# A change to a kernel

A Trainium2 kernel in raw Bass. Each change is traced through the code before it is run; then its result is given, and at the end why.

## The inputs

The reference program's inputs, by name, type and shape:

~~~text
x: float32 [2, 1024, 256]
ctx_1024: float32 [2, 77, 256]
fside_1x16xSxS2_0: float32 [1, 16, 1024, 77]
mask_Bx1x1xS2_ff0: float32 [2, 1, 1, 77]
L0_attn_Wq: float32 [256, 256]
L0_attn_Wk: float32 [256, 256]
L0_attn_Wv: float32 [256, 256]
L0_attn_Wff: float32 [256, 256]
L0_attn_bff: float32 [256]
L0_xattn_Wq: float32 [256, 1024]
L0_xattn_Wk: float32 [256, 1024]
L0_xattn_Wv: float32 [256, 1024]
L0_xattn_Wo: float32 [1024, 256]
L0_xattn_bo: float32 [256]
L0_ffn_ln_g: float32 [256]
L0_ffn_ln_b: float32 [256]
L0_ffn_attn_w: float32 [256, 256]
L0_ffn_attn_b: float32 [256]
L0_ffn_gate_w: float32 [256, 8]
L0_ffn_w1: float32 [8, 256, 1024]
L0_ffn_b1: float32 [8, 1024]
L0_ffn_w2: float32 [8, 1024, 256]
L0_ffn_b2: float32 [8, 256]
L0_ffn_next_w: float32 [256, 256]
L0_ffn_next_b: float32 [256]
L1_attn_adj_rows: int32 [32768]
L1_attn_adj_cols: int32 [32768]
L1_attn_adj_vals: float32 [32768]
L1_attn_wq: float32 [256, 64]
L1_attn_wk: float32 [256, 64]
L1_attn_wv_w: float32 [256, 256]
L1_attn_wv_b: float32 [256]
L1_attn_qkv_w: float32 [256, 1536]
L1_attn_out_w: float32 [512, 256]
L1_attn_out_b: float32 [256]
L1_attn_conv_w: float32 [8, 1, 33, 1]
L1_xattn_Wq: float32 [256, 1024]
L1_xattn_Wk: float32 [256, 1024]
L1_xattn_Wv: float32 [256, 1024]
L1_xattn_Wo: float32 [1024, 256]
L1_ffn_Wg: float32 [8, 256, 256]
L1_ffn_Wu: float32 [8, 256, 256]
L1_ffn_Wd: float32 [8, 256, 256]
L1_ffn_Wr: float32 [256, 8]
L1_ffn_temperature: float32 [1]
~~~

## The kernel

This version passes the check below. Parts that the changes do not touch are left out, as marked.

~~~python
from contextlib import ExitStack
import numpy as np
import concourse.bass as bass
from concourse import mybir
F32 = mybir.dt.float32
F32R = mybir.dt.float32r
BF16 = mybir.dt.bfloat16
I32 = mybir.dt.int32
ALU = mybir.AluOpType
ACT = mybir.ActivationFunctionType
AX = mybir.AxisListType.X
class Signal:
    def __init__(self, sem, raised=0):
        self.sem, self.raised, self.base, self.step = sem, raised, raised, 1
    def up(self):
        self.raised += self.step
        return self.sem, self.step
    def take(self, step):
        self.base, self.step = self.raised, step
# ... lines 20 to 26 left out
    def wait_ge(self, signal, n):
        self.wait_value(signal, signal.base + n * signal.step)
# ... lines 29 to 32 left out
    def step(self, ins, signal=None):
        signal = signal or self.order
        ins.then_inc(*signal.up())
        self.wait_ge(signal, signal.count)
# ... lines 37 to 39 left out
class Kernel:
# ... lines 41 to 49 left out
    def lasting(self, step=1):
        return self.idle.pop(0).take(step)
    def semaphore_for(self, step=1):
# ... lines 53 to 55 left out
    def signals(self, n, step=1):
        return [self.semaphore_for(step) for _ in range(n)]
    def landing(self):
        return self.semaphore_for(16)
# ... lines 60 to 73 left out
    def sb(self, c, name, shape, dt=F32):
        return c.enter_context(self.nc.sbuf_tensor(name, shape, dt))
def mm(pe, o, l, r, first=True, last=True):
    return pe.e.matmul(o, l, r, start=first, stop=last, skip_group_check=True)
# ... lines 78 to 93 left out
    for job in jobs:
        n[job[0]] = out[job] = n.get(job[0], 0) + 1
    return out
class Edges:
# ... lines 98 to 101 left out
        self.K = K
        nc, sb = K.nc, K.sb
# ... lines 104 to 158 left out
        ins = ts(v, self.PL[:, 2:3], self.PL[:, 0:1], 64.0, None, ALU.is_lt, None)
# ... lines 160 to 164 left out
        ins = ts(v, self.PL[:, 2:3], self.PL[:, 2:3], 2.0 ** 100, None, ALU.mult, None)
# ... lines 166 to 183 left out
        ins = ts(v, self.GP[:, 1:2], self.PL[:, 0:1], -log4, 95 * log4, ALU.mult, ALU.add)
# ... lines 185 to 189 left out
    def edges_sp(self, sp):
        A = self.K.A
# ... lines 192 to 248 left out
        for _ in range(n):
# ... lines 250 to 259 left out
def transposed(K, pe, src, k, bk, done):
    pe.e.transpose(K.bank(bk)[:, 0:128], src[:, k, 0:128], K.ident[:, :])
    pe.e.transpose(K.bank(bk)[:, 128:256], src[:, k, 128:256], K.ident[:, :]).then_inc(*done.up())
def halves(ap):
    return ap.rearrange("p (c n) -> p c n", c=2)
# ... lines 265 to 275 left out
def stats_dve(K, v, var_dve, sd_act, before):
    SA = K.SA
    for i in range(16):
        before(i)
        ins = v.e.bn_stats(SA[:, i, 0:6], K.X[:, i, :])
    v.step(ins)
    for i in range(16):
        ins = v.e.bn_aggr(SA[:, i, 6:8], SA[:, i, 0:6])
    ins.then_inc(*var_dve.up())
    v.wait_ge(sd_act, var_dve.count)
    v.step(v.e.reciprocal(SA[:, :, 8], SA[:, :, 9]))
def stats_act(K, s, n, var_dve, sd_act):
    s.wait_ge(var_dve, n)
    s.e.activation(K.SA[:, :, 9], K.SA[:, :, 7], ACT.Sqrt, bias=K.epsc[:, 0:1]).then_inc(*sd_act.up())
def standard(K, v, i, dst):
    return v.e.tensor_scalar(dst, K.X[:, i, :], K.SA[:, i, 6:7], K.SA[:, i, 8:9], ALU.subtract, ALU.mult)
def stage_a(K, block):
    A, X, XT, ident, bank = K.A, K.X, K.XT, K.ident, K.bank
    pe, v, s, g, sp = K.pe, K.dve, K.act, K.pool, K.sp
    c = ExitStack()
    sb = K.sb
# ... lines 297 to 310 left out
    WV = sb(c, "a_WV", [128, 2, 256])
# ... lines 312 to 328 left out
    xt_pe, xt_act, prep_pe, prep_act, prep_dve, prepv_pe, prepv_act = K.signals(7)
    smax_pe, smax_dve, mrow_dve, mrow_pe, mt_act, st_pe, st_act, pv_pe = K.signals(8)
    cx_in, ct_pe, ct_act = K.landing(), K.semaphore_for(), K.semaphore_for()
    ou_act, sel_pe, rb_dve, rq_dve, out_pe, out_dve, var_dve, sd_act, norm_done, xn_pe, xn_act = K.signals(11)
# ... lines 333 to 335 left out
    def schedule():
# ... lines 337 to 376 left out
        step = 4
# ... lines 378 to 437 left out
    jobs = list(schedule())
    nth = numbered(jobs)
    place, couples, singles = {("edges",): 7}, 0, 0
    for job in jobs:
        if job[0] in ("s", "out") or job[:3] == ("prep", 0, 0) or job == ("scale", 15):
            place[job] = 2 * (couples % 2)
            couples += 1
        elif job[0] in ("st", "xt", "prep", "prep_v", "turn", "ctx", "m") or job[0] == "sums":
# ... lines 446 to 448 left out
    for job in jobs:
# ... lines 450 to 456 left out
    def tensor(_):
# ... lines 458 to 461 left out
        for job in jobs:
# ... lines 463 to 569 left out
            elif kind == "turn":
                i, = a
                bank_free(bk)
                pe.wait_ge(norm_done, i + 1)
                transposed(K, pe, X, i, bk, xn_pe)
                free[bk] = (xn_act, i + 1)
    def vector(_):
# ... lines 577 to 586 left out
        for job in jobs:
            kind, *a = job
            bk = place.get(job)
            if kind == "prep":
                b, gi, half, which = a
                H, L = HL[2 * which], HL[2 * which + 1]
# ... lines 593 to 617 left out
            elif kind == "recip":
# ... lines 619 to 622 left out
                v.e.reciprocal(RQ[:, :], SQ[:, :]).then_inc(*rq_dve.up())
# ... lines 624 to 633 left out
            elif kind == "out":
# ... lines 635 to 642 left out
                if t in (7, 11, 15):
                    ins.then_inc(*var_dve.up())
            elif kind == "root":
                r, = a
                v.wait_ge(sd_act, r + 1)
                v.step(v.e.reciprocal(K.SA[:, ROOTS[r], 8], K.SA[:, ROOTS[r], 9]))
            elif kind == "norm":
                t, = a
                standard(K, v, t, X[:, t, :]).then_inc(*norm_done.up())
# ... lines 652 to 657 left out
        S, parts = ((QS, (0, 1, 0)), (KS, (2, 2, 3)))[part % 2]
# ... lines 659 to 661 left out
    def scalar(_):
        s.wait_ge(eps_pool, 1)
        for job in jobs:
            kind, *a = job
            bk = place.get(job)
            if kind in ("xt", "turn"):
                i, = a
                s.wait_ge(xt_pe if kind == "xt" else xn_pe, i + 1)
# ... lines 670 to 672 left out
                s.e.copy(XT[:, :, i * 128:i * 128 + 128], halves(bank(bk)[:, 0:256])).then_inc(
                    *(xt_act if kind == "xt" else xn_act).up())
            elif kind == "prep":
# ... lines 676 to 680 left out
                s.e.copy(HL[2 * which][:, cols], bank(bk)).then_inc(*prep_act.up())
            elif kind == "ctx":
                b, = a
                s.wait_ge(ct_pe, b + 1)
                s.e.copy(K.CT[:, :, 77 * b:77 * b + 77], halves(bank(bk)[:, 0:154])).then_inc(*ct_act.up())
# ... lines 686 to 692 left out
            elif kind == "prep_v":
# ... lines 694 to 698 left out
                s.e.copy(VA[:, kt, :, 0:16], bank(bk)[:, 0:256].rearrange("p (h d) -> p h d", d=16)).then_inc(*prepv_act.up())
# ... lines 700 to 712 left out
            elif kind == "m":
# ... lines 714 to 717 left out
                s.e.copy(MT[:, u % 2, :], bank(bk)[0:16, 0:128]).then_inc(*mt_act.up())
            elif kind == "turn_ou":
# ... lines 720 to 724 left out
                s.e.copy(OU[u % 2][:, :], bank(7)).then_inc(*ou_act.up())
            elif kind == "root":
                r, = a
                s.wait_ge(var_dve, r + 1)
                s.e.activation(K.SA[:, ROOTS[r], 9], K.SA[:, ROOTS[r], 7], ACT.Sqrt,
                               bias=K.epsc[:, 0:1]).then_inc(*sd_act.up())
    def gpsimd(_):
        g.step(g.e.memset(ident[:, :], 0.0))
        g.step(g.e.affine_select(out=ident[:, :], in_=ident[:, :], compare_op=ALU.not_equal, fill=1.0, base=0,
                                 pattern=[[-1, 128]], channel_multiplier=1), ident_pool)
# ... lines 735 to 741 left out
        g.step(g.e.affine_select(out=sel[:, :].rearrange("p (a b) -> p a b", a=4),
                                 in_=sel[:, :].rearrange("p (a b) -> p a b", a=4),
                                 compare_op=ALU.not_equal, fill=1.0, base=-16, pattern=[[-32, 4], [0, 32]],
                                 channel_multiplier=1), sel_pool)
        for job in jobs:
# ... lines 747 to 756 left out
            elif kind == "bias":
                t, = a
                g.wait_ge(bf_in, 1)
                g.wait_ge(xt_pe, t + 1)
# ... lines 761 to 784 left out
        for job in jobs:
# ... lines 786 to 842 left out
    def __init__(self, K, WQ, WK, WV=None, WO=None):
# ... lines 844 to 846 left out
        if which in "qk":
# ... lines 848 to 853 left out
def stage_ctx(K, block, pre, scale, W, first):
    A, X, XT, CT, bank = K.A, K.X, K.XT, K.CT, K.bank
# ... lines 856 to 858 left out
    sb = K.sb
# ... lines 860 to 885 left out
    wo_pe, y_dve, yb_dve, bm_pool, xt_pe, xt_act, var_dve, sd_act = K.signals(8)
# ... lines 887 to 891 left out
    def schedule():
        if not first:
            for q in range(3):
                yield "vt", q
            for q in range(4):
                yield "u", 0, q
        for q in range(3):
            yield "k", q
        for q in range(4):
            yield "wt", q
        for k in range(2):
            for q in range(3):
                yield "m", k, q
        for i in range(16 + lag):
            if i < 16:
                yield "scores", i
            if i == 0 and first:
                for q in range(3):
                    yield "vt", q
                for q in range(4):
                    yield "u", 0, q
            if 1 <= i < 17:
                yield "turn", i - 1
            if i < 16:
                yield "exp", i
                yield "soft", i
            if i < 2:
                yield "u", 1, 2 * i
                yield "u", 1, 2 * i + 1
            if 2 <= i < 18:
                yield "out", i - 2
                if not first and i % 4 == 1:
                    yield "norm", (i - 2) // 4
            if i >= lag:
                yield "xt", i - lag
    jobs = list(schedule())
    nth = numbered(jobs)
    place, n = {}, 0
    for job in jobs:
        if job[0] in ("k", "wt", "vt"):
# ... lines 932 to 941 left out
    def tensor(_):
# ... lines 943 to 947 left out
        for job in jobs:
# ... lines 949 to 1025 left out
            elif kind == "out":
# ... lines 1027 to 1032 left out
                ins.then_inc(*wo_pe.up())
# ... lines 1034 to 1052 left out
    def vector(_):
        K.behind(v)
        for job in jobs:
# ... lines 1056 to 1076 left out
            elif kind == "scores":
# ... lines 1078 to 1091 left out
                else:
# ... lines 1093 to 1097 left out
                    v.e.reduce_max(m, ss[:, :, :], AX, negate=True).then_inc(*max_dve.up())
# ... lines 1099 to 1107 left out
            elif kind == "out":
                i, = a
                v.wait_ge(wo_pe, i + 1)
                ps = bank(6)[:, 0:256]
                if first:
                    y = YY[:, i % 4, :]
                    if i > 3:
                        v.wait_ge(xt_pe, i - 3)
                    tt(v, y, ps, X[:, i, :], ALU.add).then_inc(*y_dve.up())
                    v.wait_ge(y_dve, i + 1)
                    v.wait_ge(bo_in, 1)
                    tt(v, y, y, K.ZB[:, :], ALU.add).then_inc(*yb_dve.up())
                else:
                    tt(v, kept(i), ps, X[:, i, :], ALU.add).then_inc(*y_dve.up())
                    v.wait_ge(y_dve, i + 1)
                    v.step(v.e.bn_stats(st8[:, i % 8, 0:6], kept(i)))
                    ins = v.e.bn_aggr(st8[:, i % 8, 6:8], st8[:, i % 8, 0:6])
                    if i % 4 == 3:
                        ins.then_inc(*var_dve.up())
            elif kind == "norm":
                q, = a
                four = slice(4 * (q % 2), 4 * (q % 2) + 4)
                v.wait_ge(sd_act, q + 1)
# ... lines 1131 to 1134 left out
    def scalar(_):
        K.behind(s)
        for job in jobs:
# ... lines 1138 to 1145 left out
            elif kind == "wt" and a[0] % 2:
                q, = a
                s.wait_ge(wt_pe, q + 1)
                s.e.copy(turned(q), bank(bk)).then_inc(*wt_act.up())
            elif kind == "m":
                k, q = a
                s.wait_ge(m_pe, nth[job])
                s.e.copy(*moved(k, q, 1, bk)).then_inc(*m_act.up())
            elif kind == "u":
# ... lines 1155 to 1157 left out
                s.e.copy(*united(nth[job] - 1, 1, bk)).then_inc(*u_act.up())
# ... lines 1159 to 1170 left out
            elif kind == "turn":
                i, = a
                if i > 1:
                    s.wait_ge(wo_pe, i - 1)
                for q in range(2):
                    s.wait_ge(turn_pe, 3 * i + q + 1)
                    s.e.copy(PT[:, i % 2, 4 * q:4 * q + 4, :],
                             bank(3 + q).rearrange("p (a n) -> p a n", n=128)).then_inc(*turn_act.up())
                s.wait_ge(turn_pe, 3 * i + 3)
                s.e.copy(PT[:, i % 2, 8, :], bank(5)[:, 0:128]).then_inc(*turn_act.up())
                s.e.copy(PT[0:80, i % 2, 9, :], bank(5)[0:80, 128:256]).then_inc(*turn_act.up())
            elif kind == "xt":
                i, = a
                s.wait_ge(xt_pe, i + 1)
                s.e.copy(XT[:, :, i * 128:i * 128 + 128], halves(bank(7)[:, 0:256])).then_inc(*xt_act.up())
            elif kind == "norm":
                q, = a
                four = slice(4 * (q % 2), 4 * (q % 2) + 4)
                s.wait_ge(var_dve, q + 1)
                s.e.activation(st8[:, four, 9], st8[:, four, 7], ACT.Sqrt, bias=K.epsc[:, 0:1]).then_inc(*sd_act.up())
    def gpsimd(_):
        K.behind(g)
        for job in jobs:
            kind, *a = job
            if kind == "out" and first:
                E.send(g, 3)
            elif kind == "scores" and not first:
# ... lines 1198 to 1204 left out
    def sync(_):
        def bias(*tiles):
            for i in tiles:
# ... lines 1208 to 1210 left out
        if first:
# ... lines 1212 to 1214 left out
        else:
            dma(sp, MB[:, :, :], A["mask_Bx1x1xS2_ff0"].rearrange("b o u s -> (o u) b s").broadcast_to(
                [128, 2, 77])).then_inc(*mask_in.up())
            bias(0, 1)
        for job in jobs:
            kind, *a = job
            if kind == "u":
# ... lines 1222 to 1226 left out
                if q == 3:
# ... lines 1228 to 1231 left out
                    if not first:
                        bias(*((4, 5, 6, 7) if b else (2, 3)))
    K.run(block, tensor, vector, scalar, gpsimd, sync)
    c.close()
def stage_c(K, block):
    A, X, XT, ident, bank = K.A, K.X, K.XT, K.ident, K.bank
# ... lines 1238 to 1240 left out
    sb = K.sb
# ... lines 1242 to 1252 left out
    SR = sb(c, "c_SR", [128, 512])
    SQ = sb(c, "c_SQ", [128, 8])
    RQ = sb(c, "c_RQ", [128, 8])
    RB = [sb(c, f"c_RB{i}", [128, 512]) for i in range(2)]
    W0 = K.W0
    MX = sb(c, "c_MX", [128, 2, 2, 4, 2])
    MM = sb(c, "c_MM", [128, 8])
    MT = sb(c, "c_MT", [8, 2, 128], F32R)
    mdram = K.nc.dram_tensor("c_m", [2, 8, 128], F32R, kind="Internal").ap()
    sdram = K.nc.dram_tensor("c_s", [2, 512], F32, kind="Internal").ap()
    rdram = K.nc.dram_tensor("c_r", [128, 8], F32, kind="Internal").ap()
    m_out = [K.landing() for _ in range(2)]
    m_in = [K.landing() for _ in range(2)]
    s_out, s_in, r_out, r_in = [K.landing() for _ in range(4)]
    fill_pool = K.semaphore_for()
    k_pe, kh_act, kl_dve, q_pe, qh_act, ql_dve = K.signals(6)
    smax_pe, smax_dve, mrow_dve, mrow_pe, mt_dve = K.signals(5)
    st_pe, st_act, pv_pe, acc_dve, acc_pool, sum_pe, sr_act, rq_dve, rb_dve, ou_act, ot_pool = K.signals(11)
    xv_pe, xv_act, v_pe, v_act, v_dve = K.signals(5)
    wo_pe, wo_dve, var_dve, sd_act, norm_done, xt_pe, xt_act = K.signals(7)
    W = 32
    def direct(w):
        return w % 16 == 15
    def schedule():
        yield "prep_k", 0, 0
        yield "prep_q", 0
        yield "prep_k", 0, 1
        yield "prep_q", 1
        for b in range(2):
            yield "turn_x", b, 0
            for kt in range(8):
                if kt < 7:
                    yield "turn_x", b, kt + 1
                yield "prep_v", b, kt
                if kt < 6:
                    yield "send", 2
                if b == 0:
                    yield "s", 0, kt
                    if kt >= 4:
                        yield "s", 1, kt - 4
# ... lines 1293 to 1295 left out
            else:
# ... lines 1297 to 1300 left out
                yield "root", 0
            for w in range(16 * b, 16 * b + 16):
                first = w == 16 * b
                for n in range(8):
# ... lines 1305 to 1311 left out
                    if n == 0 and not first:
                        yield "acc", w - 1, 7
                    if w in (16, 17) and n % 2 == 0:
                        yield "norm", 4 * (w - 16) + n // 2
                    if w in (17, 18) and n % 2 == 0:
                        yield "turn", 4 * (w - 17) + n // 2
                    if n == 1 and not first and w - 2 >= 16 * b:
                        yield "recip", w - 2
                    if n == 4 and not first and w - 2 >= 16 * b:
# ... lines 1321 to 1323 left out
                    ahead = w + 1 if n < 4 else w + 2
                    if ahead < W:
                        yield "s", ahead, (n + 3) % 8
# ... lines 1327 to 1332 left out
                    elif not first:
                        yield "pv", w - 1, 6
                        yield "turn_ou", w - 1
                    if n == 5 and not first:
                        yield "sum", w - 1
                    if ahead < W:
                        yield "s", ahead, (n + 4) % 8
                    if n == 3 and w + 1 < W:
                        yield "row", w + 1
                    if n == 7 and not first:
# ... lines 1343 to 1353 left out
        for i in range(12):
            if i < 8:
                yield "out", 8 + i
            if i in (3, 7):
                yield "root", 1 + i // 4
            if i >= 4:
                yield "norm", 4 + i
                yield "turn", 4 + i
    ROOTS = (slice(0, 8), slice(8, 12), slice(12, 16))
    def turn_bank(t):
        return 7 if t < 8 else 6 + t % 2
    jobs = list(schedule())
    nth = numbered(jobs)
# ... lines 1367 to 1370 left out
    def tensor(_):
# ... lines 1372 to 1376 left out
        for job in jobs:
            kind, *a = job
            if kind == "prep_k":
# ... lines 1380 to 1384 left out
                mm(pe, bank(7), W0.WK[1][:, p * 128:p * 128 + 128], XT[:, 1, src], False, True).then_inc(*k_pe.up())
                free[7] = (kl_dve, nth[job])
            elif kind == "prep_q":
# ... lines 1388 to 1393 left out
                mm(pe, bank(7), W0.WQ[1][:, p * 128:p * 128 + 128], XT[:, 1, src], False, True).then_inc(*q_pe.up())
# ... lines 1395 to 1408 left out
            elif kind == "m":
# ... lines 1410 to 1412 left out
                pe.e.transpose(bank(7)[0:8, 0:128], MM[:, :], ident[:, :]).then_inc(*mrow_pe.up())
# ... lines 1414 to 1471 left out
            elif kind == "out":
# ... lines 1473 to 1478 left out
                ins.then_inc(*wo_pe.up())
                free[bk] = (wo_dve, t + 1)
            elif kind == "turn":
# ... lines 1482 to 1484 left out
                pe.wait_ge(norm_done, t + 1)
                transposed(K, pe, X, t, bk, xt_pe)
                free[bk] = (xt_act, t + 1)
    def vector(_):
        K.behind(v)
        for job in jobs:
            kind, *a = job
            if kind == "prep_k":
                P, half = a
                cols = slice(half * 512, half * 512 + 512)
# ... lines 1495 to 1500 left out
            elif kind == "s":
# ... lines 1502 to 1504 left out
                v.e.reduce_max(MX[:, w % 2, :, qt, kh], bank(0, 2).rearrange("p (h n) -> p h n", h=2), AX,
# ... lines 1506 to 1525 left out
            elif kind == "sum" and direct(a[0]):
# ... lines 1527 to 1529 left out
                v.e.reciprocal(RB[w % 2][:, :], bank(7)).then_inc(*rb_dve.up())
            elif kind == "recip":
# ... lines 1532 to 1535 left out
                v.e.reciprocal(RQ[:, :], SQ[:, :]).then_inc(*rq_dve.up())
# ... lines 1537 to 1540 left out
                    v.wait_ge(pv_pe, 64)
                v.e.tensor_copy(VV[:, kt, 512:1024], bank(3 + 2 * (kt % 2))).then_inc(*v_dve.up())
            elif kind == "out":
                t, = a
                v.wait_ge(wo_pe, t + 1)
                tt(v, X[:, t, :], bank(2 + t % 4)[:, 0:256], X[:, t, :], ALU.add).then_inc(*wo_dve.up())
                v.wait_ge(wo_dve, t + 1)
                v.step(tt(v, X[:, t, :], X[:, t, :], K.ZB[:, :], ALU.add))
                v.step(v.e.bn_stats(K.SA[:, t, 0:6], X[:, t, :]))
                ins = v.e.bn_aggr(K.SA[:, t, 6:8], K.SA[:, t, 0:6])
                if t in (7, 11, 15):
                    ins.then_inc(*var_dve.up())
            elif kind == "root":
                r, = a
                v.wait_ge(sd_act, r + 1)
                v.step(v.e.reciprocal(K.SA[:, ROOTS[r], 8], K.SA[:, ROOTS[r], 9]))
# ... lines 1557 to 1562 stand in the diff
            kind, *a = job
            if kind == "prep_k":
                P, half = a
                cols = slice(half * 512, half * 512 + 512)
                s.wait_ge(k_pe, nth[job])
                if P > 1:
                    s.wait_ge(st_pe, 16 * (P - 1))
                s.e.copy(KH[P % 2][:, cols], bank(7)).then_inc(*kh_act.up())
            elif kind == "prep_q":
                w, = a
                s.wait_ge(q_pe, w + 1)
                if w > 2:
                    s.wait_ge(st_pe, 8 * (w - 2))
                s.e.copy(QH[w % 3][:, :], bank(7)).then_inc(*qh_act.up())
            elif kind == "st":
                w, kt = a
# ... lines 1579 to 1585 left out
            elif kind == "turn_ou":
# ... lines 1587 to 1590 left out
                if b:
                    s.wait_ge(wo_pe, 8)
                s.e.copy(OT[:, p, qh * 512:qh * 512 + 512], bank(6)).then_inc(*ou_act.up())
            elif kind == "sum" and not direct(a[0]):
# ... lines 1595 to 1598 left out
                s.e.copy(SR[:, :], bank(7)).then_inc(*sr_act.up())
            elif kind == "turn_x":
# ... lines 1601 to 1604 left out
                s.e.copy(halves(K.LS[:, kt % 4, :]), halves(bank(6 + kt % 2)[:, 0:256])).then_inc(*xv_act.up())
            elif kind == "prep_v":
# ... lines 1607 to 1610 left out
                s.e.copy(VV[:, kt, 0:512], bank(2 + 2 * (kt % 2))).then_inc(*v_act.up())
            elif kind == "root":
                r, = a
                s.wait_ge(var_dve, r + 1)
                s.e.activation(K.SA[:, ROOTS[r], 9], K.SA[:, ROOTS[r], 7], ACT.Sqrt,
                               bias=K.epsc[:, 0:1]).then_inc(*sd_act.up())
            elif kind == "turn":
                t, = a
                s.wait_ge(xt_pe, t + 1)
                s.e.copy(XT[:, :, t * 128:t * 128 + 128], halves(bank(turn_bank(t))[:, 0:256])).then_inc(*xt_act.up())
    def gpsimd(_):
# ... lines 1622 to 1625 left out
        for job in jobs:
# ... lines 1627 to 1646 left out
    def sync(_):
# ... lines 1648 to 1650 left out
        for job in jobs:
# ... lines 1652 to 1683 left out
                            [64, 512])).then_inc(*r_in.up())
    K.run(block, tensor, vector, scalar, gpsimd, sync)
    c.close()
def row(K, name, n=256):
    return K.A[name].rearrange("(o d) -> o d", o=1).broadcast_to([128, n])
def stage_f(K, block):
    A, X, XT, bank = K.A, K.X, K.XT, K.bank
    pe, v, s, g, sp = K.pe, K.dve, K.act, K.pool, K.sp
    c = ExitStack()
    sb = K.sb
    GT = sb(c, "f_GT", [128, 2, 2048])
    AW = sb(c, "f_AW", [128, 2, 256])
    NW = sb(c, "f_NW", [128, 2, 256])
    AB = sb(c, "f_AB", [128, 256])
    NBB = sb(c, "f_NB", [128, 256])
    W1 = [sb(c, f"f_W1{i}", [128, 2, 1024]) for i in range(2)]
# ... lines 1700 to 1729 stand in the diff
                if t > 1:
# ... lines 1731 to 1815 stand in the diff
                v.wait_ge(o_pe, n + 1)
                v.wait_ge(gt_pe, 16)
                if m:
                    v.wait_ge(sum_dve, n)
                elif e > 3:
                    v.wait_ge(sum_dve, 2 * (e - 3))
# ... lines 1822 to 1866 stand in the diff
    def sync(_):
        K.behind(sp)
        def load(name, W, landed):
            dma(sp, W, A[name].rearrange("(c p) n -> p c n", p=128)).then_inc(*landed.up())
        load("L0_ffn_attn_w", AW[:, :, :], aw_in)
        dma(sp, CR[0:64, :], A["L0_ffn_b1"].rearrange("e (f p) -> (e f) p", p=128)).then_inc(*cr_in.up())
        dma(sp, CR[64:80, :], A["L0_ffn_b2"].rearrange("e (f p) -> (e f) p", p=128)).then_inc(*cr_in.up())
        dma(sp, CR[80:82, :], A["L0_ffn_ln_g"].rearrange("(f p) -> f p", p=128)).then_inc(*cr_in.up())
        dma(sp, CR[82:84, :], A["L0_ffn_ln_b"].rearrange("(f p) -> f p", p=128)).then_inc(*cr_in.up())
        dma(sp, AB[:, :], row(K, "L0_ffn_attn_b")).then_inc(*rows_in.up())
        dma(sp, NBB[:, :], row(K, "L0_ffn_next_b")).then_inc(*rows_in.up())
        for e in range(8):
            if e > 1:
                sp.wait_ge(y_pe, 2 * (e - 1))
            dma(sp, W1[e % 2][:, :, :], A["L0_ffn_w1"][e].rearrange("(c p) n -> p c n", p=128)).then_inc(*w1_in[e % 2].up())
            dma(sp, W2[e % 2][:, :, :], A["L0_ffn_w2"][e].rearrange("(c p) n -> p c n", p=128)).then_inc(*w2_in[e % 2].up())
            if e == 1:
                load("L0_ffn_next_w", NW[:, :, :], nw_in)
            if e == 3:
                K.ahead.load(sp, A, ahead_in)
    K.run(block, tensor, vector, scalar, gpsimd, sync)
    c.close()
class Ahead:
    def __init__(self, K, c):
        sb = K.sb
# ... lines 1892 to 1898 left out
        self.XL = sb(c, "d_XL", [128, 2, 128])
        self.K = K
# ... lines 1901 to 1908 left out
def stage_d(K, block, W1, tiles):
    A, X, XT, bank = K.A, K.X, K.XT, K.bank
    pe, v, s, g, sp = K.pe, K.dve, K.act, K.pool, K.sp
    adj = K.edges.adj
    H = K.ahead
    WA, WOUT, WVW, WQK, TT, VBB, OBB, XL = [t[:, :, :] for t in (H.WA, H.WOUT, H.WVW, H.WQK, H.TT)] + [
        H.VBB[:, :], H.OBB[:, :], H.XL[:, :, :]]
    c = ExitStack()
    sb = K.sb
# ... lines 1918 to 1928 left out
    M = {n: sb(c2, "d_" + n, [128, 4, 64]) for n in ("AT", "z", "zT", "xzT", "t", "I4", "W3", "W2")}
# ... lines 1930 to 1933 left out
    s3 = sb(c2, "d_s3", [128, 4, 3])
    s1 = sb(c2, "d_s1", [128, 2, 3, 8])
# ... lines 1936 to 1938 left out
    WQ, WK, WV, WO = tiles
# ... lines 1940 to 1945 left out
    aj_in = [K.landing() for _ in range(8)]
    wt_pe, wt_act, wt_dve, l_pe, l_act, lb_dve, fill_pool, i4_dve, bo_pool = K.signals(9)
    a2_pe, a2s_dve, a2e_act, a2_dve, col_pe, rm_dve, rmt_pe, inv_dve, sc_pe, sc_dve, at_pe, at_dve, z0_dve = K.signals(13)
    xz_pe, xzT_pe, xzT_act, t7_dve, p15_pe, t15_dve, p13_pe, t13_dve, z_pe, zT_pe, z_dve, zT_act = K.signals(12)
    v_pe, v_act, m_pe, m_act, b_pe, b_dve = K.signals(6)
    r3_pe, m3_dve, e3_act, r3_dve, t3_pe, t3_act, w3_pe, w3_dve = K.signals(8)
    r1_pe, s1_dve, e1_act, p1_dve, t1_pe, a1_act, w2_pe, w2_dve = K.signals(8)
    o_pe, o_act, o_dve, e_pe, eb_dve, en_dve, en_pool, et_pe, et_act = K.signals(9)
    q_pe, q_act, adj_pe, ar_dve, x2_dve = K.signals(5)
    mx_dve, mxt_pe, neg_dve, bc_pe, bc_dve, ex_act, tot_pe, al_dve = K.signals(8)
# ... lines 1956 to 1979 left out
    def schedule():
# ... lines 1981 to 2034 left out
    jobs = list(schedule())
    nth = numbered(jobs)
    place, n = {}, 4
    for job in jobs:
        if job[0] in ("wt", "v", "m", "b", "s3", "t3", "w3", "s1", "t1", "o"):
# ... lines 2040 to 2042 left out
        elif job[0] in ("e", "et", "qk", "adj"):
# ... lines 2044 to 2048 left out
    def tensor(_):
# ... lines 2050 to 2060 left out
        for job in jobs:
# ... lines 2062 to 2112 left out
            elif kind == "rm":
# ... lines 2114 to 2116 left out
                pe.e.transpose(bank(2)[0:1, 128:256], RM[:, 1:2], K.ident[:, :]).then_inc(*rmt_pe.up())
# ... lines 2118 to 2232 left out
            elif kind == "e":
# ... lines 2234 to 2237 left out
                pe.wait_ge(o_dve, 2 * (i // 4 + 1))
# ... lines 2239 to 2266 left out
        pe.e.transpose(bank(1)[0:1, 0:128], r_[:, 0:1], K.ident[:, :]).then_inc(*mxt_pe.up())
# ... lines 2268 to 2271 left out
    def vector(_):
# ... lines 2273 to 2275 left out
        for h in range(2):
            rows = slice(64 * h, 64 * h + 64)
            v.e.tensor_copy(M["I4"][rows, :, :],
                            K.ident[rows, 64 * h:64 * h + 64].unsqueeze(1).broadcast_to([64, 4, 64])).then_inc(*i4_dve.up())
        for job in jobs:
# ... lines 2281 to 2313 left out
            elif kind == "rm":
# ... lines 2315 to 2317 left out
                v.e.reciprocal(R1[:, 3:4], R1[:, 2:3]).then_inc(*inv_dve.up())
# ... lines 2319 to 2350 left out
            elif kind == "s3":
                p, = a
                v.wait_ge(r3_pe, p + 1)
                v.e.reduce_max(s3[:, p, 0:1], bank(bk, 2), AX, negate=True).then_inc(*m3_dve.up())
            elif kind == "w3":
                p, = a
                v.wait_ge(e3_act, p + 1)
                v.e.reciprocal(s3[:, p, 2:3], s3[:, p, 1:2]).then_inc(*r3_dve.up())
# ... lines 2359 to 2379 left out
            elif kind == "w2":
                v.wait_ge(w2_pe, 1)
                v.e.tensor_copy(M["W2"][:, :, :], low(2)).then_inc(*w2_dve.up())
            elif kind == "o":
                half, p = a
                if p % 2:
                    v.wait_ge(o_pe, nth[job])
                    v.e.tensor_copy(OT[p][:, 512 * half:512 * half + 512], bank(bk)).then_inc(*o_dve.up())
# ... lines 2388 to 2418 left out
    def scalar(_):
        K.behind(s)
        for job in jobs:
            kind, *a = job
            bk = place.get(job)
            if kind == "wt" and not a[0]:
                w, j = a
                s.wait_ge(wt_pe, nth[job])
                s.e.copy(WT[w][:, 2 * j:2 * j + 2, :], bank(bk).rearrange("p (q n) -> p q n", q=2)).then_inc(*wt_act.up())
# ... lines 2428 to 2435 left out
            elif kind == "v":
                i, = a
                s.wait_ge(v_pe, i + 1)
                s.e.copy(VV[:, i, :], bank(bk)).then_inc(*v_act.up())
# ... lines 2440 to 2443 left out
            elif kind == "xzT":
                it, = a
                s.wait_ge(xzT_pe, it + 1)
                s.e.copy(M["xzT"][:, :, :], low(1)).then_inc(*xzT_act.up())
# ... lines 2448 to 2458 left out
            elif kind == "t3":
# ... lines 2460 to 2463 left out
                s.e.copy(P3T[p % 2][:, 4 * q:4 * q + 4, :], bank(bk).rearrange("p (a n) -> p a n", a=4)).then_inc(*t3_act.up())
# ... lines 2465 to 2468 left out
            elif kind == "t1":
                i, = a
                s.wait_ge(t1_pe, i + 1)
                s.e.copy(A1T[:, :, 128 * i:128 * i + 128], bank(bk).rearrange("p (a n) -> p a n", a=4)).then_inc(*a1_act.up())
            elif kind == "o":
                half, p = a
                if p % 2 == 0:
                    s.wait_ge(o_pe, nth[job])
                    s.wait_ge(w3_pe, 4)
                    s.e.copy(OT[p][:, 512 * half:512 * half + 512], bank(bk)).then_inc(*o_act.up())
            elif kind == "et":
                i, = a
                s.wait_ge(et_pe, i + 1)
                s.e.copy(ET[:, :, 128 * i:128 * i + 128], halves(bank(bk)[:, 0:256])).then_inc(*et_act.up())
            elif kind == "qk":
                i, = a
                s.wait_ge(q_pe, i + 1)
                s.e.copy(QK[:, i, :], bank(bk)[:, 0:128]).then_inc(*q_act.up())
        s.wait_ge(bc_dve, 1)
        s.e.activation(AR[:, :], AR[:, :], ACT.Exp, bias=r_[:, 2:3], accum_out=r_[:, 3:4]).then_inc(*ex_act.up())
# ... lines 2489 to 2520 left out
def stage_gate(K, block, EN, VB, al):
    X, XT, SA, bank = K.X, K.XT, K.SA, K.bank
# ... lines 2523 to 2526 left out
    sig_act, sq_act, dif_dve, mul_dve, mul_pool, mix_dve, var_dve, sd_act, rs_dve = K.signals(9)
    x_act, x_dve, xt_pe, xt_act, xt_dve = K.signals(5)
    def mixed(engine, i):
        engine.wait_ge(mul_pool if i % 2 else mul_dve, i // 2 + 1)
    def tensor(_):
        K.behind(pe)
        for i in range(16):
            if i < 8:
                pe.wait_ge(x_act, i + 1)
            else:
                pe.wait_ge(x_dve, i - 7)
            if i > 3:
                t = i - 4
                pe.wait_ge(xt_dve if t > 8 and t % 2 else xt_act, (t - 7) // 2 if t > 8 and t % 2 else min(t, 8) + 1 + max(t - 8, 0) // 2)
            transposed(K, pe, X, i, 2 + i % 4, xt_pe)
    def vector(_):
        K.behind(v)
        def roots(k):
            tiles = slice(8 * k, 8 * k + 8)
            v.wait_ge(sd_act, k + 1)
# ... lines 2547 to 2549 left out
        for n in range(19):
# ... lines 2551 to 2562 left out
            if n > 2:
# ... lines 2564 to 2567 left out
                if i % 8 == 7:
                    ins.then_inc(*var_dve.up())
            if n == 12:
                roots(0)
                sst(v, NM[:, :], SA[:, 0:8, 6], -1.0, SA[:, 0:8, 8], ALU.mult, ALU.mult).then_inc(*rs_dve.up())
        roots(1)
        for i in range(8, 16):
            standard(K, v, i, X[:, i, :]).then_inc(*x_dve.up())
            if i > 9 and i % 2:
                t = i - 2
                v.wait_ge(xt_pe, t + 1)
                v.e.tensor_copy(XT[:, :, t * 128:t * 128 + 128], halves(bank(2 + t % 4)[:, 0:256])).then_inc(*xt_dve.up())
        v.wait_ge(xt_pe, 16)
        v.e.tensor_copy(XT[:, :, 15 * 128:16 * 128], halves(bank(2 + 15 % 4)[:, 0:256])).then_inc(*xt_dve.up())
    def scalar(_):
# ... lines 2583 to 2590 left out
        for k in range(2):
            tiles = slice(8 * k, 8 * k + 8)
            s.wait_ge(var_dve, k + 1)
# ... lines 2594 to 2617 left out
def stage_h(K, block, out):
    A, X, XT, bank = K.A, K.X, K.XT, K.bank
    pe, v, s, g, sp = K.pe, K.dve, K.act, K.pool, K.sp
    c = ExitStack()
    sb = K.sb
# ... lines 2623 to 2636 left out
    HT = [sb(c, f"h_HT{i}", [128, 2, 512]) for i in range(2)]
    wr_in, te_in, out_in = [K.landing() for _ in range(3)]
    w_in = [K.landing() for _ in range(2)]
    wh_act, wl_dve, xh_act, xl_dve, lt_pool, r_pe, z_dve, inh_act = K.signals(8)
    cen_dve, abs_act, w_act, fb_act, route_dve = K.signals(5)
    up_pe, silu_act, ht_dve, down_pe, acc_dve, var_dve, sd_act, x_dve = K.signals(8)
    CENTER, LOWER, UPPER = float(np.exp(-1.0)), float(0.5 - np.log(4.0 / 3.0)), 0.5
    jobs = [(e, tb) for e in range(8) for tb in range(4)]
# ... lines 2645 to 2781 left out
        g.step(g.e.affine_select(out=LT[:, :, :], in_=LT[:, :, :], compare_op=ALU.is_ge, fill=1.0, base=0, pattern=[[-1, 8], [1, 8]],
                          channel_multiplier=0), lt_pool)
# ... lines 2784 to 2800 left out
def build(nc, A, out):
    with ExitStack() as ctx:
        K = Kernel(nc, ctx, A)
        PS = ctx.enter_context(nc.psum_tensor("PS", [128, 4096], F32))
        K.bank = lambda i, n=1: PS[:, 512 * i:512 * (i + n)]
        K.X = K.sb(ctx, "X", [128, 16, 256])
        K.XT = K.sb(ctx, "XT", [128, 2, 2048])
        K.ident = K.sb(ctx, "ident", [128, 128])
        K.epsc = K.sb(ctx, "epsc", [128, 1])
        K.onesf = K.sb(ctx, "onesf", [128, 128])
        K.ZB = K.sb(ctx, "ZB", [128, 256])
        K.stt = K.sb(ctx, "stt", [128, 4, 16])
        K.LS = K.sb(ctx, "LS", [128, 4, 256])
        K.SA = K.sb(ctx, "SA", [128, 16, 10])
        K.CT = K.sb(ctx, "CT", [128, 2, 154])
        K.EE = K.sb(ctx, "e_EE", [128, 256])
        K.IXE = K.sb(ctx, "e_IX", [128, 256], I32)
        parts = ExitStack()
        K.HL = [K.sb(parts, f"a_{n}", [128, 1024], F32R) for n in ("QH", "QL", "KH", "KL")]
        QH, QL, KH, KL = [t[:, :].bitcast(F32) for t in K.HL]
        K.W0 = Weights(K, (QH, QL), (KH, KL))
        ectx = ExitStack()
        K.edges = Edges(K, ectx)
        with nc.Block() as block:
# ... lines 2825 to 2831 left out
            last = ExitStack()
            WQ, WK, WV = [K.sb(last, "g_" + n, [128, 2, 1024]) for n in ("WQ", "WK", "WV")]
            WO = K.sb(last, "g_WO", [128, 8, 256])
            W1 = Weights(K, (WQ[:, 0, :], WQ[:, 1, :]), (WK[:, 0, :], WK[:, 1, :]), WV[:, :, :], WO[:, :, :])
            ahead = ExitStack()
# ... lines 2837 to 2845 left out
def kernel(**inputs):
# ... lines 2847 to 2850 left out
    for name in inputs:
        if name in _UNUSED:
            continue
        if name == "L1_attn_conv_w":
# ... lines 2855 to 2860 left out
            A["conv_toeplitz"] = nc.dram_tensor("in_conv", a.shape, F32, kind="ExternalInput").ap()
# ... lines 2862 to 2870 left out
        A[key] = nc.dram_tensor(f"in_{key}", a.shape, mybir.dt.from_np(a.dtype), kind="ExternalInput").ap()
# ... lines 2872 to 2875 left out
~~~

## The check

Each version is built for the chip and then run in the instruction-level simulator with its race detector on. The run must end, and the outputs must be finite and agree with the reference within bounds. A version can fail by a data race, a semaphore race, a deadlock, NaN or inf, wrong values, a read of memory that it has not written, or a refusal by the build. The simulator fills memory that was never written with NaN and refuses most reads of bytes that still belong to an earlier tile.

## Change 1, to the kernel above

~~~diff
--- before.py
+++ after.py
@@ -1557,6 +1557,9 @@
             elif kind == "norm":
                 t, = a
                 standard(K, v, t, X[:, t, :]).then_inc(*norm_done.up())
+                v.wait_ge(norm_done, t + 1)
+                v.step(v.e.bn_stats(K.SA[:, t, 0:6], X[:, t, :]))
+                v.e.bn_aggr(K.SA[:, t, 6:8], K.SA[:, t, 0:6])
     def scalar(_):
         K.behind(s)
         for job in jobs:
@@ -1700,30 +1703,65 @@
     W2 = [sb(c, f"f_W2{i}", [128, 8, 256]) for i in range(2)]
     HT = [sb(c, f"f_HT{i}", [128, 8, 256]) for i in range(2)]
     YT = [sb(c, f"f_YT{i}", [128, 2, 256]) for i in range(2)]
+    TN = sb(c, "f_TN", [128, 4, 256])
     TM = sb(c, "f_TM", [128, 4, 256])
     CR = sb(c, "f_CR", [84, 128])
     CC = sb(c, "f_CC", [128, 84])
-    aw_in, cr_in, rows_in, nw_in = [K.landing() for _ in range(4)]
+    aw_in, cr_in, rows_in, nw_in, ahead_in = [K.landing() for _ in range(5)]
     w1_in = [K.landing() for _ in range(2)]
     w2_in = [K.landing() for _ in range(2)]
-    cc_pe, cc_dve, var_dve, sd_act, n_dve, nt_pe, nt_act = K.signals(7)
+    cc_pe, cc_dve, sd_act, n_dve, nt_pe, nt_act = K.signals(6)
     a_pe, a_dve, at_dve, gt_pe, gt_act = K.signals(5)
     h_pe, h_act, y_pe, y_dve, o_pe, o_dve, gelu_act, sum_dve = K.signals(8)
-    x_dve, xt_pe, xt_act, xl_dve = K.signals(4)
-    ahead_in = K.landing()
+    var_dve, root_act, x_dve, xt_pe, xt_act, xl_dve = K.signals(6)
     gt_pair = [GT[:, k, :].rearrange("p (m t) -> p m t", m=2) for k in range(2)]
+    SA = K.SA
+    by_half = SA[:, :, :].rearrange("p (m e) n -> p m e n", m=2)
+    tiles = [e + 8 * m for e in range(8) for m in range(2)]
+    LATE = (slice(0, 6), slice(6, 8))
+    def schedule():
+        for i in range(20):
+            if i < 16:
+                yield "turn", i
+            if 2 <= i < 18:
+                yield "a", i - 2
+            if i >= 4:
+                yield "turn_g", i - 4
+        for e in range(8):
+            n = 0
+            for f in range(8):
+                yield "h", e, f
+                if e == 7:
+                    yield "xt", f
+            for d in range(2):
+                yield "y", e, d
+                if e == 7:
+                    yield "xt", 8 + 2 * d
+                    yield "xt", 9 + 2 * d
+            if e == 6:
+                yield "root", 0
+            for m in range(2):
+                yield "o", e, m
+        yield "root", 1
+        for n in range(12, 16):
+            yield "xt", n
+    jobs = list(schedule())
+    def xt_bank(n):
+        return 7 if n < 12 else (7, 0, 1, 2)[n - 12]
     def tensor(_):
         K.behind(pe)
         pe.wait_ge(cr_in, 4)
-        pe.e.transpose(bank(7)[:, 0:84], CR[:, :], K.ident[0:84, 0:84]).then_inc(*cc_pe.up())
-        for i in range(19):
-            if i < 16:
+        pe.e.transpose(bank(0)[:, 0:84], CR[:, :], K.ident[0:84, 0:84]).then_inc(*cc_pe.up())
+        for job in jobs:
+            kind, *a = job
+            if kind == "turn":
+                i, = a
                 pe.wait_ge(n_dve, i + 1)
                 if i > 1:
                     pe.wait_ge(nt_act, 2 * (i - 1))
-                transposed(K, pe, TM, i % 4, 2 + i % 2, nt_pe)
-            if 1 <= i < 17:
-                t = i - 1
+                transposed(K, pe, TN, i % 4, 2 + i % 2, nt_pe)
+            elif kind == "a":
+                t, = a
                 bk = 4 + t % 2
                 pe.wait_ge(nt_act, 2 * (t + 1))
                 pe.wait_ge(aw_in, 1)
@@ -1731,85 +1769,109 @@
                     pe.wait_ge(a_dve, t - 1)
                 mm(pe, bank(bk)[:, 0:256], XT[:, 0, 128 * t:128 * t + 128], AW[:, 0, :], True, False)
                 mm(pe, bank(bk)[:, 0:256], XT[:, 1, 128 * t:128 * t + 128], AW[:, 1, :], False, True).then_inc(*a_pe.up())
-            if i >= 3:
-                t = i - 3
+            elif kind == "turn_g":
+                t, = a
                 pe.wait_ge(at_dve, t + 1)
                 if t > 1:
                     pe.wait_ge(gt_act, t - 1)
-                elif t == 1:
-                    pe.wait_ge(cc_dve, 1)
                 transposed(K, pe, TM, t % 4, 6 + t % 2, gt_pe)
-        for e in range(8):
-            w1, w2, ht, yt = W1[e % 2], W2[e % 2], HT[e % 2], YT[e % 2]
-            for f in range(8):
+            elif kind == "h":
+                e, f = a
                 bk = f % 3
-                o = bank(bk)[:, 0:256]
+                n = 8 * e + f
                 pe.wait_ge(w1_in[e % 2], e // 2 + 1)
                 pe.wait_ge(gt_act, 16)
-                n = 8 * e + f
+                pe.wait_ge(cc_dve, 1)
                 if f > 2:
                     pe.wait_ge(h_act, n - 2)
                 elif e:
                     pe.wait_ge(h_act, 8 * (e - 1) + (6 + f if f < 2 else 5) + 1)
                 for k in range(2):
-                    ins = mm(pe, o.rearrange("p (m t) -> p m t", m=2), w1[:, k, 128 * f:128 * f + 128],
+                    ins = mm(pe, bank(bk)[:, 0:256].rearrange("p (m t) -> p m t", m=2), W1[e % 2][:, k, 128 * f:128 * f + 128],
                              gt_pair[k][:, :, 128 * e:128 * e + 128], k == 0, k == 1)
                 ins.then_inc(*h_pe.up())
-            for d in range(2):
-                bk = 3 + d
+            elif kind == "y":
+                e, d = a
                 pe.wait_ge(w2_in[e % 2], e // 2 + 1)
                 if e:
                     pe.wait_ge(y_dve, 2 * e - 1 + d)
                 for f in range(8):
                     pe.wait_ge(h_act, 8 * e + f + 1)
-                    ins = mm(pe, bank(bk)[:, 0:256], w2[:, f, 128 * d:128 * d + 128], ht[:, f, :], f == 0, f == 7)
+                    ins = mm(pe, bank(3 + d)[:, 0:256], W2[e % 2][:, f, 128 * d:128 * d + 128], HT[e % 2][:, f, :], f == 0, f == 7)
                 ins.then_inc(*y_pe.up())
-            for m in range(2):
-                bk = 5 + m
+            elif kind == "o":
+                e, m = a
                 pe.wait_ge(y_dve, 2 * (e + 1))
                 pe.wait_ge(nw_in, 1)
                 if e:
                     pe.wait_ge(o_dve, 2 * e - 1 + m)
                 for k in range(2):
-                    ins = mm(pe, bank(bk)[:, 0:256], yt[:, k, 128 * m:128 * m + 128], NW[:, k, :], k == 0, k == 1)
+                    ins = mm(pe, bank(5 + m)[:, 0:256], YT[e % 2][:, k, 128 * m:128 * m + 128], NW[:, k, :], k == 0, k == 1)
                 ins.then_inc(*o_pe.up())
-        for i in range(16):
-            bk = 2 + i % 4
-            pe.wait_ge(x_dve, i + 1)
-            if i > 3:
-                pe.wait_ge(xt_act, i - 3)
-            elif bk in (3, 4):
-                pe.wait_ge(y_dve, 16)
-            elif bk == 5:
-                pe.wait_ge(o_dve, 16)
-            else:
-                pe.wait_ge(h_act, 64)
-            transposed(K, pe, X, i, bk, xt_pe)
+            elif kind == "xt":
+                n, = a
+                pe.wait_ge(x_dve, n + 1)
+                if n < 13:
+                    pe.wait_ge(gt_act, 16)
+                    if n:
+                        pe.wait_ge(xt_act, n)
+                else:
+                    pe.wait_ge(h_act, 64)
+                transposed(K, pe, X, tiles[n], xt_bank(n), xt_pe)
     def vector(_):
         K.behind(v)
+        def norm(i):
+            if i > 3:
+                v.wait_ge(nt_pe, i - 3)
+            standard(K, v, i, TN[:, i % 4, :]).then_inc(*n_dve.up())
+        def normed(n):
+            standard(K, v, tiles[n], X[:, tiles[n], :]).then_inc(*x_dve.up())
+        v.wait_ge(sd_act, 1)
+        v.step(v.e.reciprocal(SA[:, :, 8], SA[:, :, 9]))
+        for i in range(3):
+            norm(i)
         v.wait_ge(cc_pe, 1)
-        v.e.tensor_copy(CC[:, :], bank(7)[:, 0:84]).then_inc(*cc_dve.up())
-        stats_dve(K, v, var_dve, sd_act, lambda i: None)
-        for i in range(19):
-            if i < 16:
-                if i > 3:
-                    v.wait_ge(gt_pe, i - 3)
-                standard(K, v, i, TM[:, i % 4, :]).then_inc(*n_dve.up())
-            if 1 <= i < 17:
-                t = i - 1
+        v.e.tensor_copy(CC[:, :], bank(0)[:, 0:84]).then_inc(*cc_dve.up())
+        norm(3)
+        for job in jobs:
+            kind, *a = job
+            if kind == "a":
+                t, = a
                 v.wait_ge(a_pe, t + 1)
+                if t > 3:
+                    v.wait_ge(gt_pe, t - 3)
                 tt(v, TM[:, t % 4, :], bank(4 + t % 2)[:, 0:256], X[:, t, :], ALU.add).then_inc(*a_dve.up())
                 v.wait_ge(a_dve, t + 1)
                 v.wait_ge(rows_in, 2)
                 tt(v, TM[:, t % 4, :], TM[:, t % 4, :], AB[:, :], ALU.add).then_inc(*at_dve.up())
-        for e in range(8):
-            for d in range(2):
+                if t + 4 < 16:
+                    norm(t + 4)
+            elif kind == "y":
+                e, d = a
                 v.wait_ge(y_pe, 2 * e + d + 1)
                 if e > 1:
                     v.wait_ge(o_pe, 2 * (e - 1))
                 ts(v, YT[e % 2][:, d, :], bank(3 + d)[:, 0:256], CC[:, 64 + 2 * e + d:65 + 2 * e + d], None, ALU.add,
                    None).then_inc(*y_dve.up())
-            for m in range(2):
+                if e == 7 and d == 0:
+                    for m in range(2):
+                        v.wait_ge(xt_act, 10)
+                        landmarks(m, 0, 5)
+            elif kind == "root":
+                r, = a
+                es = LATE[r]
+                if r:
+                    v.step(v.e.bn_aggr(SA[:, 15, 6:8], SA[:, 15, 0:6]), var_dve)
+                v.wait_ge(root_act, r + 1)
+                v.step(v.e.reciprocal(by_half[:, :, es, 8], by_half[:, :, es, 9]))
+                for n in range(12 if r else 0, 16 if r else 6):
+                    normed(n)
+            elif kind == "h":
+                e, f = a
+                if e == 7 and f < 6:
+                    normed(6 + f)
+            elif kind == "o":
+                e, m = a
                 i = e + 8 * m
                 n = 2 * e + m
                 tm = TM[:, i % 4, :]
@@ -1822,45 +1884,62 @@
                 tt(v, tm, bank(5 + m)[:, 0:256], NBB[:, :], ALU.add).then_inc(*o_dve.up())
                 v.wait_ge(gelu_act, n + 1)
                 tt(v, X[:, i, :], X[:, i, :], tm, ALU.add).then_inc(*sum_dve.up())
-        v.wait_ge(sum_dve, 16)
-        stats_dve(K, v, var_dve, sd_act, lambda i: None)
-        for i in range(16):
-            standard(K, v, i, X[:, i, :]).then_inc(*x_dve.up())
-        for q in range(4):
-            v.wait_ge(xt_act, 4 * q + 4)
-            ins = v.e.tensor_reduce(K.ahead.XL[:, :, 32 * q:32 * q + 32],
-                                    XT[:, :, 512 * q:512 * q + 512].rearrange("p c (m l) -> p c m l", l=16), AX, ALU.add)
+                v.wait_ge(sum_dve, n + 1)
+                v.step(v.e.bn_stats(SA[:, i, 0:6], X[:, i, :]))
+                if n < 15:
+                    ins = v.e.bn_aggr(SA[:, i, 6:8], SA[:, i, 0:6])
+                    if n == 11:
+                        ins.then_inc(*var_dve.up())
+        v.wait_ge(xt_act, 12)
+        for m in range(2):
+            landmarks(m, 5, 6)
+        v.wait_ge(xt_act, 16)
+        for m in range(2):
+            ins = landmarks(m, 6, 8)
         ins.then_inc(*xl_dve.up())
+    def landmarks(m, first, last):
+        a, b = 8 * m + first, 8 * m + last
+        return v.e.tensor_reduce(K.ahead.XL[:, :, 8 * a:8 * b],
+                                 XT[:, :, 128 * a:128 * b].rearrange("p c (m l) -> p c m l", l=16), AX, ALU.add)
     def scalar(_):
         K.behind(s)
-        stats_act(K, s, 1, var_dve, sd_act)
+        s.e.activation(SA[:, :, 9], SA[:, :, 7], ACT.Sqrt, bias=K.epsc[:, 0:1]).then_inc(*sd_act.up())
         s.wait_ge(cc_dve, 1)
-        for i in range(19):
-            if i < 16:
+        for job in jobs:
+            kind, *a = job
+            if kind == "turn":
+                i, = a
                 s.wait_ge(nt_pe, i + 1)
                 for k in range(2):
                     s.e.activation(XT[:, k, i * 128:i * 128 + 128], bank(2 + i % 2)[:, 128 * k:128 * k + 128], ACT.Identity,
                                    bias=CC[:, 82 + k:83 + k], scale=CC[:, 80 + k:81 + k]).then_inc(*nt_act.up())
-            if i >= 3:
-                t = i - 3
+            elif kind == "turn_g":
+                t, = a
                 s.wait_ge(gt_pe, t + 1)
                 s.e.copy(GT[:, :, t * 128:t * 128 + 128], halves(bank(6 + t % 2)[:, 0:256])).then_inc(*gt_act.up())
-        for e in range(8):
-            for f in range(8):
+            elif kind == "h":
+                e, f = a
                 n = 8 * e + f
                 s.wait_ge(h_pe, n + 1)
                 if e > 1:
                     s.wait_ge(y_pe, 2 * (e - 1))
                 s.e.activation(HT[e % 2][:, f, :], bank(f % 3)[:, 0:256], ACT.Gelu,
                                bias=CC[:, 8 * e + f:8 * e + f + 1]).then_inc(*h_act.up())
-            for m in range(2):
+            elif kind == "o":
+                e, m = a
                 i = e + 8 * m
                 s.wait_ge(o_dve, 2 * e + m + 1)
                 s.e.activation(TM[:, i % 4, :], TM[:, i % 4, :], ACT.Gelu).then_inc(*gelu_act.up())
-        stats_act(K, s, 2, var_dve, sd_act)
-        for i in range(16):
-            s.wait_ge(xt_pe, i + 1)
-            s.e.copy(XT[:, :, i * 128:i * 128 + 128], halves(bank(2 + i % 4)[:, 0:256])).then_inc(*xt_act.up())
+            elif kind == "root":
+                r, = a
+                es = LATE[r]
+                s.wait_ge(var_dve, r + 1)
+                s.e.activation(by_half[:, :, es, 9], by_half[:, :, es, 7], ACT.Sqrt, bias=K.epsc[:, 0:1]).then_inc(*root_act.up())
+            elif kind == "xt":
+                n, = a
+                i = tiles[n]
+                s.wait_ge(xt_pe, n + 1)
+                s.e.copy(XT[:, :, i * 128:i * 128 + 128], halves(bank(xt_bank(n))[:, 0:256])).then_inc(*xt_act.up())
     def gpsimd(_):
         K.behind(g)
         K.edges.send(g, 52)
~~~

### Trace

1. The hunks, in order.
 - stage_c `norm`: after `standard`, a wait on `norm_done`, then `bn_stats` and `bn_aggr` into `K.SA[:, t, 0:8]`.
 - stage_f allocation: `TN` [128,4,256] is added (4 KiB per partition) and `ahead_in` moves. There are 25 plain signals against 24 before, with `root_act` new. `by_half`, `tiles`, `LATE` and `schedule` are new.
 - tensor: the `CR` transpose moves from bank 7 to bank 0. Turns read `TN`, and final transposes `xt` use bank 7 and then banks 0, 1, 2.
 - vector: `stats_dve` is gone, `norm` and `normed` are helpers, statistics sit in `o`, and roots come in two parts. `landmarks` fills `XL`.
 - scalar: one early Sqrt, two `root` jobs, and `xt` copies in `tiles` order.

2. stage_c statistics. Does the new `bn_aggr` destroy a mean that is still needed? `standard` reads `SA[:, t, 6:7]` and `SA[:, t, 8:9]`, and raises `norm_done`. `v.wait_ge(norm_done, t + 1)` follows before any write. The norms run t = 0..3 at w=16, 4..7 at w=17, then 8..15 for i = 4..11, so the count matches t+1. `bn_stats` is under `v.step`, so `bn_aggr` reads finished data. X[t] is only read, as PE's transpose also does.

3. Can a new write to column 7 meet ACT's root? Root 0 reads tiles 0..7 and norm 0 follows `v.wait_ge(sd_act, 1)`. Root 1 (tiles 8..11) comes at i=3 and norm 8 at i=4. Root 2 (12..15) comes at i=7 and norm 12 at i=8. While root 2 runs, norms 8..11 touch other tiles. Closed by `v.wait_ge(sd_act, r + 1)`.

4. The last `bn_aggr` of stage_c has no increment, and ACT in stage_f reads `SA[:, :, 7]` after `K.behind(s)`. The bodies of `run` and `behind` are left out, and so are the lines that call the stages. Printed code already passes X and XT between stages through them (`stage_f` reads X on DVE and overwrites XT on ACT). Whether their barrier covers an instruction without an increment, and whether stage_f directly follows stage_c, cannot be seen. This stays a residual risk.

5. Start of stage_f. ACT: Sqrt, `sd_act` 1, then a wait on `cc_dve`. DVE: `sd_act`, the stepped reciprocal, norms 0..2, then `cc_pe`. PE issues the `CR` transpose first and depends only on DMA. There is no cycle. All 16 tiles have mean and variance from step 2. ACT reads `CC` only after `cc_dve` 1.

6. First pipeline, with the counts.
 - i=0..2: turns 0..2 need `n_dve` 1..3. Job a 0 needs `nt_act` 2.
 - DVE at a 0 ends with norm(4), whose wait is `nt_pe` 1, already met. PE turn 4 is reached after a 1, so `n_dve` 5 arrives.
 - At t=8: `gt_pe` ≥ 5 means turn_g 4, whose slot is TM 0, has been read. PE issues that at i=8, before a 8 at i=10. norm(12) waits `nt_pe` 9, which freed TN slot 0.
 - t=11 issues norm(15). Job turn_g 15 comes at i=19 with `at_dve` 16.
 Splitting TN from TM removes the shared slot: TN is freed by `nt_pe` and TM by `gt_pe`.

7. Bank hand-over to the experts. Bank 0 held the `CR` transpose, and each `h` has `pe.wait_ge(cc_dve, 1)`. Bank 2 was read by ACT in the turns, and `gt_act` 16 is later on ACT. Banks 4 and 5 were read by DVE; `gt_act` 16 follows `gt_pe` 16 and `at_dve` 16, hence `a_dve` 16. Banks 6 and 7 are covered by `gt_act` 16. Rotation of h: at e=7, f=0, `h_act` 48+7=55 covers h(6,6). At f=3, n=59 waits 57, which is h(7,0). All correct.

8. Statistics inside `o`. For n=0: `sum_dve` is waited to 1, `bn_stats` is stepped, `bn_aggr` is issued. At n=11 (e=5, m=1) `bn_aggr` raises `var_dve` to 1, after the twelve tiles with e<6. The Trainium skill's ScalarE/VectorE queue statement is that these are strict FIFO, and the old `stats_dve` hands its last `bn_aggr` over in this form too. n=12..14 raise nothing; n=15 leaves `bn_aggr` to `root` 1, which steps it on `var_dve` to 2. `bn_stats` of tile 15 was stepped. ACT waits r+1 = 1, then 2. Counts agree.

9. Root 0. DVE order at e=6: y 0, y 1, root 0, o 0. ACT order: h(6,0..7), root 0, o. DVE's y(6,1) needs `y_pe` 14, which needs `h_act` 56, and ACT gives that before its root. ACT then needs `var_dve` 1 from e=5. `root_act` 1 frees DVE. No cycle. `by_half[:, :, 0:6, …]` covers tiles 0..5 and 8..13; tiles[0..11] are exactly those. The second root covers 6, 7, 14, 15, which are tiles[12..15].

10. Interleaved transposes at e=7. PE: h(7,0), xt 0, …, h(7,7), xt 7, y 0, xt 8, xt 9, y 1, xt 10, xt 11. `x_dve` reaches 6 at root 0 and 12 after DVE's h(7,5), with no wait in DVE's h jobs. DVE stops in y(7,0) for `xt_act` 10: is that a cycle? Of DVE's counts, PE's y(7,0) itself waits only for `y_dve` 13, raised by y(6,0); xt 8 and xt 9 need `x_dve` 9 and 10, already raised. ACT then reaches 10 and DVE goes on. PE's y(7,1) needs `y_dve` 14, from e=6. It closes.

11. Last transposes. xt 12 uses bank 7 after `xt_act` 12. n = 13, 14, 15 use banks 0, 1, 2 after `h_act` 64, when ACT has read every h result. Each is used once, so no `xt_act` wait is needed. X tiles 6, 7, 14, 15 are normalised after `root_act` 2.

12. Landmarks. At `xt_act` 10, n=0..9 are e 0..4 in both halves, and `landmarks(m, 0, 5)` reads 640 columns per half into 40 outputs. ACT may be writing tiles 5 and 13 then: columns 640..767 and 1664..1791, outside 0..639 and 1024..1663. Count 12 gives e=5 and 16 gives the rest. The outputs 0..39, 40..47, 48..63 and the same +64 fill all 128 `XL` columns. The `landmarks` name is bound before `K.run` calls `vector`.

13. XT reuse: xt copies overwrite normalised columns that only the `a` matmuls read, finished long before by `a_pe` 16 through `gt_act` 16. Operands: `by_half` slices are strided SBUF fp32 with one partition dim; `bn_aggr` takes six values; all legal as printed. The total SBUF use cannot be formed, since `Ahead` and `Edges` sizes are left out; growth is 4 KiB. One more semaphore is few beside stage_d's lists.

14. Weighing: no printed line shows a cycle, wrong count or unordered access. The riskiest new access is ACT's Sqrt over `SA[:, :, 7]` across the stage boundary, ordered by `K.behind(s)`; inside the stage it is the wait for `xt_act` 10 in y(7,0), closed by PE's `y_dve` 13 need. The forecast is a pass, with residual risk at the boundary and in space.

Verdict before the run: it passes the check (chance of passing: 80 in 100).

### Result

The version failed with a data race.

~~~text
RaceCondition: Single-core race (core 0)
READ(SA) without proper synchronization with prior op WRITE(SA) which is DVE instruction #1210, but this READ is only synchronized with DVE instructions through #1209.
Prior Instruction I-14496 : DVE BNStatsAggregate wait:S[s1]>=158 out=[dt.float32@SA_set+156:[[160, 128], [1, 2]]] in=[dt.float32@SA_set+150:[[160, 128], [1, 6]]] 
Current Instruction I-18459 : ACT Activation wait:S[s3]>=197 out=[dt.float32@SA_set+9:[[160, 128], [10, 16]]] in=[dt.float32@SA_set+7:[[160, 128], [10, 16]], dt.float32@epsc_set:[[1, 128], [1, 1]], 1, 0] func=ActivationFunctionType.Sqrt  update:S[s62]++1
~~~

## Trying a fix

Step 4 named it: #1210 writes `SA`+156, columns 6:8 of tile 15, and ACT's Sqrt reads `SA`+7 onward, synchronized through #1209, likely the stepped `bn_stats`. DVE must wait for `bn_aggr` before leaving stage_c; stepping it there supplies that. Stage_f's later aggregates are already counted.

~~~diff
--- before.py
+++ after.py
@@ -1560,5 +1560,5 @@
                 v.wait_ge(norm_done, t + 1)
                 v.step(v.e.bn_stats(K.SA[:, t, 0:6], X[:, t, :]))
-                v.e.bn_aggr(K.SA[:, t, 6:8], K.SA[:, t, 0:6])
+                v.step(v.e.bn_aggr(K.SA[:, t, 6:8], K.SA[:, t, 0:6]))
     def scalar(_):
         K.behind(s)
~~~

`v.step` raises DVE's order signal from `bn_aggr` and makes DVE wait for it, so whatever orders ACT behind stage_c now includes that write. The target count comes from the signal itself; no tile, bank or semaphore is added, and the wait is on DVE's own instruction, so no cycle arises. Left over is a fault later in stage_f that the race hid, or a use of the order count in left-out code; both look unlikely. Chance of passing: 88 in 100.

The patched version passed the check.

The run confirms that stepping `bn_aggr` removes the race, and the check found no other fault; it was not run on a chip. How `K.run` and `K.behind` put ACT behind that step stands in left-out lines, so this part of the try rests on the run alone. The patch cures the fault but adds more order than needed: none of the 16 aggregates had an increment of its own, but only tile 15's had no later DVE increment that the Sqrt was ordered behind, yet all 16 get an increment and a wait. "DVE must wait" is too strong: an increment on `bn_aggr` that ACT waits for also orders the read.

## Why change 1 failed

By the Trainium skill's PSUM page, completion is signalled by an increment attached to the producing instruction.

In the passing kernel stage_c ended DVE's work with `standard(...).then_inc(*norm_done.up())`, and stage_f computed its own statistics, handing them over by `var_dve`.

On a chip nothing shown orders the variance of tile 15 before the Sqrt, so a stale value is possible; whether timing would expose it is not run.

The trace in hindsight. Step 4 reached the place yet left it as a residual risk. Step 5 then assumed it away with "All 16 tiles have mean and variance from step 2", and step 14 called the access "ordered by `K.behind(s)`", which step 4 had not established.

The printed code argued against it. `Signal.up` counts only increments, so a wait built on signals cannot name an instruction that raises none. In stage_f nothing is printed for DVE between `K.behind(v)` and `v.wait_ge(sd_act, 1)`, which waits for the Sqrt itself, so no later increment there covers it. The comparison with X and XT in step 4 was unequal: the last DVE write of X carried `norm_done`, and ACT's last XT copy carried `xt_act`. In the patched version the aggregate carries an increment too.

Step 8 holds: in `stats_dve` the last `bn_aggr` carries `var_dve` and covers the ones before it, and in stage_f the unsignalled ones are likewise followed by a DVE increment that ACT waits on. The signal count of step 1 (25 against 24) and the e = 7 waits of step 10 hold.

To carry over. When a change lets another engine read a result, across a stage boundary as anywhere else, check that the write itself or a later compute instruction on the same in-order engine carries an increment, and that the reader waits for that increment, directly or through other waits.
